# A change to a kernel

A Trainium2 kernel in Tile. Each change is traced through the code before it is run; then its result is given, and at the end why.

## The inputs

From the reference program:

~~~python
kernel_name = 'mk_flamingo_gated_d2_seqx_r4_34f6e3'
~~~

The reference program's inputs, by name, type and shape:

~~~text
x: float32 [4, 512, 512]
ctx_2048: float32 [4, 512, 512]
mask_BxSxS2_ff0: float32 [4, 512, 512]
g_xattn: float32 [2]
g_ffn: float32 [2]
L0_xattn_wq: float32 [512, 512]
L0_xattn_bq: float32 [512]
L0_xattn_wk: float32 [512, 512]
L0_xattn_bk: float32 [512]
L0_xattn_wv: float32 [512, 512]
L0_xattn_bv: float32 [512]
L0_xattn_wo: float32 [512, 512]
L0_xattn_bo: float32 [512]
L0_ffn_gate_up_packed: int32 [2816, 64]
L0_ffn_gate_up_scales: float16 [4, 2816]
L0_ffn_down_packed: int32 [512, 176]
L0_ffn_down_scales: float16 [11, 512]
L1_xattn_wq: float32 [512, 2048]
L1_xattn_wk: float32 [512, 512]
L1_xattn_wv: float32 [512, 512]
L1_xattn_wo: float32 [2048, 512]
L1_xattn_wk_ctx: float32 [512, 512]
L1_xattn_wv_ctx: float32 [512, 512]
L1_xattn_q_norm_w: float32 [128]
L1_xattn_k_norm_w: float32 [128]
L1_ffn_router_w: float32 [64, 512]
L1_ffn_w_gate: float32 [64, 512, 192]
L1_ffn_w_up: float32 [64, 512, 192]
L1_ffn_w_down: float32 [64, 192, 512]
~~~

## The kernel

This version passes the check below. Parts that the changes do not touch are left out, as marked.

~~~python
# ... lines 1 to 5 stand in the diff
import concourse.bass as bass
import concourse.tile as tile
from concourse import mybir, bass_isa
from concourse.bass_utils import run_bass_kernel_spmd
F32 = mybir.dt.float32
F16 = mybir.dt.float16
I32 = mybir.dt.int32
U16 = mybir.dt.uint16
AF = mybir.ActivationFunctionType
ALU = mybir.AluOpType
AX = mybir.AxisListType
PSUM = bass.MemoryType.PSUM
DRAM = bass.MemoryType.DRAM
P = 128
B, N, C = 4, 512, 512
NT = N // P
MAGIC = 12582912.0
EXP_MASK = 0x7F800000
ONE_BITS = 127 << 23
# ... lines 25 to 31 stand in the diff
        self.ctx, self.tc, self.nc, self.a = ctx, tc, tc.nc, a
        self.pre = ""
        self.newton_dve = False
        nc = self.nc
        self.const = ctx.enter_context(tc.tile_pool(name="const", bufs=1))
        self.dram = ctx.enter_context(tc.tile_pool(name="scratch", bufs=1, space=DRAM))
        c = self.const
        self.ident = c.tile([P, P], F32, name="ident")
        nc.sync.dma_start(out=self.ident, in_=a["c_ident"])
        self.ones = c.tile([P, P], F32, name="ones")
# ... lines 42 to 45 left out
        self.late = c
        d = self.dram
        self.qd = [d.tile([N, 16, P], F16, name=f"qd{b}") for b in range(B)]
        self.kd = [d.tile([N, 16, P], F16, name=f"kd{b}") for b in range(B)]
        self.vd = [d.tile([N, 2, C], F16, name=f"vd{b}") for b in range(B)]
        self.k1d = [d.tile([2 * N, 8 * P], F16, name=f"k1d{b}") for b in range(B)]
        self.v1d = [d.tile([2 * N, 8 * P], F16, name=f"v1d{b}") for b in range(B)]
        self.q1d = [d.tile([N, 4, 8 * P], F16, name=f"q1d{b}") for b in range(B)]
        self.x1d = d.tile([B * N, C], F32, name="x1d")
        self.x2d = d.tile([B * N, C], F32, name="x2d")
        self.xhd = d.tile([B * N + P, C + 64], F32, name="xhd")
        self.wgud = d.tile([22, P, 8 * P], F16, name="wgud")
        self.wdd = d.tile([11, P, 2, C], F16, name="wdd")
        self.vs0 = c.tile([P, B], F32, name="vs0")
        self.vs1 = c.tile([P, B], F32, name="vs1")
        self.vi1 = c.tile([P, B], F32, name="vi1")
        self.tg = c.tile([P, 4], F32, name="tg")
        nc.scalar.activation(self.tg, g, AF.Tanh)
    def rows(self, t, b, j):
        return t[(b * NT + j) * P : (b * NT + j + 1) * P, :]
# ... lines 66 to 80 left out
    def pow2_scale(self, v, pool, name, n=1, top=13):
# ... lines 82 to 87 left out
        nc.vector.reciprocal(d, s)
# ... lines 89 to 112 left out
    def split(self, x, hi, lo, eng="act"):
# ... lines 114 to 116 left out
        elif eng == "pool":
# ... lines 118 to 120 left out
        nc.vector.tensor_tensor(lo, x, hi, ALU.subtract)
    def load_pair(self, src, hi, lo, stage_pool, pool, name, k, n):
        nc = self.nc
        st = stage_pool.tile([P, k, n], F32, name="stage")
        nc.sync.dma_start(out=st, in_=src)
        am = self.sm.tile([P, 1], F32, name=self.pre + "lp_am")
        nc.vector.tensor_reduce(am, st, AX.XY, ALU.max, apply_absolute_value=True)
        mx = self.all_max(am, name)
        s, d = self.pow2_scale(mx, pool, name)
        nc.scalar.activation(hi, st, AF.Copy, scale=s)
        nc.vector.scalar_tensor_tensor(lo, st, s, hi, ALU.mult, ALU.subtract)
        mxk = pool.tile([P, 1], F32, name=name + "_mx")
        nc.gpsimd.tensor_scalar(mxk, mx, 1.0, 0.0, ALU.mult, ALU.add)
        return d, mxk
    def ln_stats(self, xs, pool, name):
        nc, n = self.nc, len(xs)
        st = self.sm.tile([P, n, 6], F32, name=self.pre + "ln_st")
        mv = pool.tile([P, n, 2], F32, name=name + "_mv")
        for j in range(n):
            nc.vector.bn_stats(st[:, j, :], xs[j])
            nc.vector.bn_aggr(mv[:, j, :], st[:, j, :])
        ve = self.sm.tile([P, n], F32, name=self.pre + "ln_ve")
        nc.gpsimd.tensor_scalar(ve, mv[:, :, 1], 1.0, 1e-5, ALU.mult, ALU.add)
        return mv, self.rsqrt(ve, n, pool, name + "_rstd")
    def quant(self, x, qm, hp):
        nc = self.nc
        am = self.sm.tile([P, 1], F32, name=self.pre + "q_am")
        nc.vector.tensor_reduce(am, x, AX.X, ALU.max, apply_absolute_value=True)
# ... lines 149 to 151 left out
        nc.vector.reciprocal(r, s)
# ... lines 153 to 156 left out
    def mm3(self, ps, a, b, start, stop):
        for i, (x, y) in enumerate(THREE):
            self.nc.tensor.matmul(ps, a(x), b(y), start=start and i == 0, stop=stop and i == 2)
    def open_l0(self, es):
        self.l0 = es.enter_context(self.tc.tile_pool(name="l0", bufs=1))
    def stage_a(self, es):
        nc, tc, a = self.nc, self.tc, self.a
        rows = self.rows
        E = es.enter_context
        self.sm = sm = E(tc.tile_pool(name="asm", bufs=4))
        wp = E(tc.tile_pool(name="aw", bufs=1))
        pj = E(tc.tile_pool(name="apj", bufs=1, space=PSUM))
        psw = E(tc.tile_pool(name="apw", bufs=1, space=PSUM))
        xp = E(tc.tile_pool(name="ax", bufs=5))
        ap_ = E(tc.tile_pool(name="aa", bufs=2))
        tp = E(tc.tile_pool(name="atmp", bufs=8))
        hp = E(tc.tile_pool(name="ah", bufs=3))
        es_ = ExitStack()
        stp = es_.enter_context(tc.tile_pool(name="ast", bufs=2))
        pairs = {}
        for nm in ("wk", "wv", "wkc", "wvc"):
            pairs[nm] = wp.tile([P, 2, 4, C], F16, name=nm + "p")
# ... lines 179 to 182 left out
        for i, t in enumerate((bq, bk, bv)):
            nc.vector.tensor_reduce(bmx[:, i : i + 1], t, AX.X, ALU.max, apply_absolute_value=True)
        nc.gpsimd.tensor_scalar(bq, bq, ISD, 0.0, ALU.mult, ALU.add)
        inv, mxw = {}, {}
        for nm, src in (("wk", "wkT"), ("wv", "wvT"), ("wkc", "L1wkc"), ("wvc", "L1wvc")):
            inv[nm], mxw[nm] = self.load_pair(
                a[src].rearrange("(k p) o -> p k o", p=P), pairs[nm][:, 0], pairs[nm][:, 1], stp, wp, "d" + nm, 4, C)
        qwq, swq, wqmx = self.quant_weight("wq", wp, stp, psw)
        self.qwo, swo, _ = self.quant_weight("wo", self.l0, stp, psw)
# ... lines 192 to 195 left out
        st = stp.tile([P, 4, C], F32, name="stage")
        nc.sync.dma_start(out=st, in_=a["L1wv"].rearrange("(k p) o -> p k o", p=P))
        am = self.sm.tile([P, 1], F32, name=self.pre + "lp_am")
        nc.vector.tensor_reduce(am, st, AX.XY, ALU.max, apply_absolute_value=True)
# ... lines 200 to 208 left out
        nc.vector.tensor_reduce(kmx, knw, AX.X, ALU.max, apply_absolute_value=True)
        ks, self.kw_inv = self.pow2_scale(kmx, self.late, "kws", top=-1)
        nc.vector.tensor_scalar(knw, knw, ks, None, ALU.mult)
        knb = knw.rearrange("p (a d) -> p a d", a=1).to_broadcast([P, 4, P])
        def prep(b):
            self.sm, self.pre = sm, "c"
            cs = []
            cam = self.sm.tile([P, NT], F32, name=self.pre + "cam")
            for j in range(NT):
                ct = xp.tile([P, C], F32, name="ct", bufs=4)
                nc.scalar.dma_start(out=ct, in_=rows(a["ctx"], b, j))
                nc.vector.tensor_reduce(cam[:, j : j + 1], ct, AX.X, ALU.max, apply_absolute_value=True)
                cs.append(ct)
            csc, cinv = self.pow2_scale(cam, ap_, "csc", NT)
            condT = ap_.tile([P, 2, 4, N], F16, name="condT")
            for j in range(NT):
                hl = hp.tile([P, 2, C], F16, name="hl")
                nc.scalar.activation(hl[:, 0], cs[j], AF.Copy, scale=csc[:, j : j + 1])
                nc.vector.scalar_tensor_tensor(hl[:, 1], cs[j], csc[:, j : j + 1], hl[:, 0], ALU.mult, ALU.subtract)
                nc.sync.dma_start_transpose(
                    condT[:, :, :, j * P : (j + 1) * P].rearrange("p s c n -> p (s c) n"),
                    hl.rearrange("p s c -> p (s c)"))
            cm = self.sm.tile([P, 1], F32, name=self.pre + "cm")
            nc.vector.tensor_reduce(cm, cam, AX.X, ALU.max)
            cmx = self.all_max(cm, "cmx")
            bnd = self.sm.tile([P, 3], F32, name=self.pre + "bnd")
            for i, nm in enumerate(("wk", "wv", "wvc")):
                t = self.sm.tile([P, 1], F32, name=self.pre + "bnd_t")
                nc.vector.scalar_tensor_tensor(t, cmx, 512.0, mxw[nm], ALU.mult, ALU.mult)
# ... lines 238 to 243 left out
            nc.vector.tensor_tensor(d, ek, eq, ALU.subtract)
# ... lines 245 to 251 left out
            nc.vector.reciprocal(na, pa)
            s2, i2 = self.pow2_scale(bnd[:, 1:3], ap_, "sv", 2)
            nc.vector.tensor_scalar(self.vs0[:, b : b + 1], s2[:, 0:1], 1.0, None, ALU.mult)
            nc.vector.tensor_scalar(self.vs1[:, b : b + 1], s2[:, 1:2], 1.0, None, ALU.mult)
# ... lines 256 to 259 left out
            nc.vector.tensor_scalar(bvs, bv, s2[:, 0:1], None, ALU.mult)
# ... lines 261 to 271 left out
        for b in range(B):
            condT, pa, bks, bvs, dk, dv, dk1, dv1 = nxt
            for j in range(NT):
# ... lines 275 to 287 left out
                st = ap_.tile([P, 16, 2, 2, 32], F16, name="stk", bufs=2)
# ... lines 289 to 307 left out
                if j % 2 == 0:
                    xs = []
                    for i in range(2):
                        xt = xp.tile([P, C], F32, name="xt", bufs=4)
                        nc.scalar.dma_start(out=xt, in_=rows(a["x"], b, j + i))
                        xs.append(xt)
                    mv, rstd = self.ln_stats(xs, ap_, "ln0")
                xh = tp.tile([P, C], F32, name="xh", bufs=2)
# ... lines 316 to 328 left out
                st = ap_.tile([P, 16, 2, 2, 32], F16, name="stq", bufs=2)
# ... lines 330 to 335 left out
    def quant_weight(self, nm, pool, stp, psp):
        nc, a = self.nc, self.a
        st = stp.tile([P, 4, C], F32, name="stage")
        nc.sync.dma_start(out=st, in_=a[nm].rearrange("(t p) c -> p t c", p=P))
        am = self.sm.tile([P, 4], F32, name=self.pre + "w_am")
        nc.vector.tensor_reduce(am, st, AX.X, ALU.max, apply_absolute_value=True)
# ... lines 342 to 357 left out
        mx = pool.tile([P, 1], F32, name=nm + "mx")
# ... lines 359 to 389 left out
    def open_b(self, es):
        tc = self.tc
        E = es.enter_context
# ... lines 393 to 398 left out
        self.psS = E(tc.tile_pool(name="bpsS", bufs=3, space=PSUM))
        self.psO = E(tc.tile_pool(name="bpsO", bufs=2, space=PSUM))
# ... lines 401 to 414 left out
    def attend0(self, b):
        nc, a, rows = self.nc, self.a, self.rows
        sm = self.bsm
        att, to, ho = self.batt, self.bt, self.bh
        V = att.tile([P, NT, 2, C], F16, name="V", bufs=1)
# ... lines 420 to 423 left out
        for np_ in range(2):
# ... lines 425 to 429 left out
            for hg in range(4):
                qS, kS = self.q_next, self.kS0[hg]
                pts = []
                for h4 in range(4):
# ... lines 434 to 437 left out
                    hd = hg * 4 + h4
                    if h4 % 2 == 0:
                        pt2 = self.bpt.tile([P, 2, 2, 2, NT, P], F16, name="pt")
                        hl2 = att.tile([P, 2, 2, 2, N], F16, name="phl")
                    hl = hl2[:, h4 % 2]
                    mx = sm.tile([P, 2], F32, name="bmx")
                    pf = [att.tile([P, N], F32, name="pf", bufs=5) for _ in range(2)]
                    for jj in range(2):
                        S = self.psS.tile([P, N], F32, name="S")
                        nc.tensor.matmul(S, qS[:, h4, bass.ts(jj, P)], kS[:, h4, :], start=True, stop=True)
                        nc.vector.tensor_tensor_reduce(pf[jj], S, mk[:, jj], 1.0, -3.0e38, ALU.add, ALU.max, mx[:, jj : jj + 1])
                    nm = sm.tile([P, 2], F32, name="bnm")
# ... lines 450 to 463 left out
                O = self.psO.tile([P, 2 * P], F32, name="O")
                for mb in range(NT):
                    for i, (sp, s2) in enumerate(THREE):
                        for h4 in range(4):
                            hd = hg * 4 + h4
# ... lines 469 to 475 left out
            for jj in range(2):
                j = np_ * 2 + jj
                xt = to.tile([P, C], F32, name="xr")
# ... lines 479 to 484 left out
                rs = sm.tile([P, 16], F32, name="brs")
# ... lines 486 to 503 left out
    def decode(self, es):
        nc, tc, a = self.nc, self.tc, self.a
        E = es.enter_context
        dp = E(tc.tile_pool(name="dec", bufs=2))
        d1 = E(tc.tile_pool(name="dec1", bufs=1))
        sm = self.sm = E(tc.tile_pool(name="decs", bufs=4))
        self.pre = "dc"
        inv = {}
        def scales(nm, src, n):
            sc = d1.tile([P, n], F16, name="sc" + nm)
# ... lines 514 to 516 left out
            mx = self.all_max(am, nm)
# ... lines 518 to 527 left out
            lo = d1.tile([P, n], F32, name="scl" + nm)
# ... lines 529 to 544 left out
        for t0 in range(0, 22, T2):
# ... lines 546 to 548 left out
            for t in range(t0, t0 + T2):
                hl = dp.tile([P, 2, C], F16, name="dhl")
# ... lines 551 to 558 left out
        self.sm, self.pre = sm, "dc"
        dh, dl = scales("d", a["ds"], 4 * 11)
        for t in range(4):
# ... lines 562 to 564 left out
            hl = dp.tile([P, 2, 11 * P], F16, name="dhld", bufs=1)
# ... lines 566 to 575 left out
        self.sm = sm
        dg, s = inv["g"]
        dd, _ = inv["d"]
        l = self.late
# ... lines 580 to 585 left out
    def open_f(self, es):
        tc = self.tc
        E = es.enter_context
        self.fx = E(tc.tile_pool(name="fx", bufs=5))
# ... lines 590 to 595 left out
    def norm_T(self, src, b, pre, xp, tp, xT_pool, bufs=1):
        nc = self.nc
        xT = xT_pool.tile([P, 2, 4, N], F16, name=pre + "xT", bufs=bufs)
        for j0 in range(0, NT, 2):
            xs = []
            for j in range(2):
                xt = xp.tile([P, C], F32, name=pre + "xs", bufs=3)
                nc.scalar.dma_start(out=xt, in_=self.rows(src, b, j0 + j))
                xs.append(xt)
            self.pre = pre
            mv, rstd = self.ln_stats(xs, self.sm, pre + "ln")
            rs = self.sm.tile([P, 2], F32, name=pre + "rs9")
            nc.gpsimd.tensor_scalar(rs, rstd, 512.0, 0.0, ALU.mult, ALU.add)
            for j in range(2):
                nc.vector.tensor_scalar(xs[j], xs[j], mv[:, j, 0:1], rs[:, j : j + 1], ALU.subtract, ALU.mult)
                hl = tp.tile([P, 2, C], F16, name=pre + "hl")
                self.split(xs[j], hl[:, 0], hl[:, 1], "pool")
                nc.sync.dma_start_transpose(
                    xT[:, :, :, bass.ts(j0 + j, P)].rearrange("p s c n -> p (s c) n"), hl.rearrange("p s c -> p (s c)"))
        return xT
    def ffn0(self, b):
        nc = self.nc
        sm = self.sm = self.fsm
        xT = self.norm_T(self.x1d, b, "f", self.fx, self.ft, self.ft)
        yield
        hs = []
        for i in range(11):
# ... lines 623 to 626 left out
            for u in range(2):
                p_ = self.fps.tile([P, N], F32, name=f"gu{u}")
                for k in range(4):
                    self.mm3(p_, lambda s: w[:, u, s, k, :], lambda s: xT[:, s, k, :], k == 0, k == 3)
                ps.append(p_)
            t = self.ft.tile([P, N], F32, name="th")
            nc.scalar.activation(t, ps[0], AF.Tanh, scale=self.f_g)
            nc.vector.scalar_tensor_tensor(t, t, 1.0, ps[0], ALU.add, ALU.mult)
            nc.vector.scalar_tensor_tensor(t, ps[1], 2.0 ** -50, t, ALU.mult, ALU.mult)
            h = self.fh.tile([P, 2, N], F16, name="h")
            self.split(t, h[:, 0], h[:, 1], "pool" if i % 2 else "act")
            hs.append(h)
            if b == 0:
                nc.scalar.dma_start(out=self.wdT[:, i], in_=self.wdd[i])
            yield
        for j in range(NT):
            y = self.fps.tile([P, C], F32, name=f"gu{j % 2}")
            for i in range(11):
                self.mm3(y, lambda s: hs[i][:, s, bass.ts(j, P)], lambda s: self.wdT[:, i, s, :], i == 0, i == 10)
            xr = self.fx.tile([P, C], F32, name="fxr", bufs=2)
            nc.scalar.dma_start(out=xr, in_=self.rows(self.x1d, b, j))
            junk = self.ft.tile([P, C], F32, name="th")
            ss = sm.tile([P, 1], F32, name="y_ss")
            nc.scalar.activation(junk, y, AF.Square, scale=self.f_y, accum_out=ss)
# ... lines 651 to 656 left out
            nc.vector.scalar_tensor_tensor(xr, y, r2, xr, ALU.mult, ALU.add)
            nc.scalar.dma_start(out=self.rows(self.x2d, b, j), in_=xr)
            yield
    def rope_tables(self, pool, nw, name, top):
# ... lines 661 to 663 left out
        nc.vector.tensor_reduce(m, w, AX.X, ALU.max, apply_absolute_value=True)
        s, d = self.pow2_scale(m, self.late, name, top=top)
        nc.vector.tensor_scalar(w, w, s, None, ALU.mult)
        A = pool.tile([P, NT, P], F32, name=name + "A")
        Bt = pool.tile([P, NT, P], F32, name=name + "B")
        nc.sync.dma_start(out=A, in_=a["c_cos"].rearrange("(j p) d -> p j d", p=P))
        nc.sync.dma_start(out=Bt, in_=a["c_sin"].rearrange("(j p) d -> p j d", p=P))
        bc = lambda x: x.rearrange("p (a d) -> p a d", a=1).to_broadcast([P, NT, x.shape[1]])
# ... lines 672 to 683 left out
    def open_c(self, es):
        self.newton_dve = True
        nc, tc, a = self.nc, self.tc, self.a
        E = es.enter_context
# ... lines 688 to 690 left out
        self.sm = self.csm
        self.pre = "C"
# ... lines 693 to 696 left out
        with tc.tile_pool(name="cst", bufs=2) as stp:
# ... lines 698 to 700 left out
            for g in range(4):
                d, _ = self.load_pair(w[g], self.wq1[:, 0, :, bass.ts(g, C)], self.wq1[:, 1, :, bass.ts(g, C)], stp, c, f"dq1{g}", 4, C)
                self.dq1.append(d)
                yield
                self.sm, self.pre = sm, "C"
            self.dk1, _ = self.load_pair(a["L1wk"].rearrange("(k p) o -> p k o", p=P), self.wk1[:, 0], self.wk1[:, 1], stp, c, "dk1", 4, C)
            self.dv1, _ = self.load_pair(a["L1wv"].rearrange("(k p) o -> p k o", p=P), self.wv1[:, 0], self.wv1[:, 1], stp, c, "dv1", 4, C)
        self.ct = E(tc.tile_pool(name="ct", bufs=2))
        self.qA, self.qB, self.qw_inv = self.rope_tables(c, a["qnw"], "qn", -1)
        self.kA, self.kB, _ = self.rope_tables(c, a["knw"], "kn", -1)
        nc.vector.tensor_scalar(self.qA, self.qA, 2.0 ** -18, None, ALU.mult)
        nc.vector.tensor_scalar(self.qB, self.qB, 2.0 ** -18, None, ALU.mult)
        self.sc1 = self.late.tile([P, 4], F32, name="sc1")
# ... lines 714 to 721 left out
        self.scn = self.late.tile([P, B * NT, 16], F32, name="scn")
        self.dkv = c.tile([P, 1], F32, name="dkv")
        nc.vector.tensor_scalar(self.dkv, self.dk1, 2.0 ** -9, None, ALU.mult)
        self.dvs = c.tile([P, B], F32, name="dvs")
        nc.vector.tensor_scalar(self.dvs, self.vs1, self.dv1, 2.0 ** -9, ALU.mult, ALU.mult)
    def qkv1(self, b):
        nc = self.nc
        self.sm = self.csm
        tp = self.ct
        xT = self.norm_T(self.x2d, b, "q", tp, tp, tp, 2)
        yield
        for j in range(NT):
            self.sm = self.csm
            ns = bass.ts(j, P)
            self.pre = "ck"
            ps = self.cps.tile([P, C], F32, name="k_ps")
            for k in range(4):
                self.mm3(ps, lambda s: xT[:, s, k, ns], lambda s: self.wk1[:, s, k, :], k == 0, k == 3)
# ... lines 740 to 742 left out
            self.k_rows(ps, self.dkv, 1.0, self.k1d[b][N + j * P : N + (j + 1) * P], tp, tp, table)
            ps = self.cps.tile([P, C], F32, name="v_ps", bufs=1)
            for k in range(4):
                self.mm3(ps, lambda s: xT[:, s, k, ns], lambda s: self.wv1[:, s, k, :], k == 0, k == 3)
            self.v_rows(ps, self.dvs[:, b : b + 1], self.v1d[b][N + j * P : N + (j + 1) * P], tp)
            self.pre = "cq"
            ss = self.sm.tile([P, 16], F32, name="q_ss")
            for g in range(4):
                ps = self.cps.tile([P, C], F32, name="q_ps")
                for k in range(4):
                    self.mm3(ps, lambda s: xT[:, s, k, ns], lambda s: self.wq1[:, s, k, bass.ts(g, C)], k == 0, k == 3)
                for h in range(4):
                    junk = tp.tile([P, P], F32, name="qjunk")
                    nc.scalar.activation(junk, ps[:, bass.ts(h, P)], AF.Square, accum_out=ss[:, g * 4 + h : g * 4 + h + 1])
# ... lines 757 to 762 left out
                nc.vector.tensor_tensor(qh[:, :, 1], t3, qh[:, :, 0], ALU.subtract)
                nc.scalar.dma_start(out=self.q1d[b][ns, g, :], in_=qh.rearrange("p h s d -> p (h s d)"))
# ... lines 765 to 768 left out
            for g in range(4):
                nc.vector.tensor_scalar(self.scn[:, b * NT + j, g * 4 : g * 4 + 4], r[:, g * 4 : g * 4 + 4], self.sc1[:, g : g + 1], None, ALU.mult)
            yield
    def open_d(self, es):
        nc, tc, a = self.nc, self.tc, self.a
        E = es.enter_context
        self.dw = E(tc.tile_pool(name="dw", bufs=1))
        self.dsm = E(tc.tile_pool(name="dsm", bufs=4))
        self.sm = self.dsm
        self.pre = "D"
        self.wo1 = self.dw.tile([P, 2, 16, C], F16, name="wo1")
        w = a["L1wo"].rearrange("(h p) o -> p h o", p=P)
        with tc.tile_pool(name="dst", bufs=2) as stp:
            am = self.sm.tile([P, 4], F32, name="wo_am")
            for i in range(4):
                st = stp.tile([P, 4, C], F32, name="stage")
                nc.sync.dma_start(out=st, in_=w[:, 4 * i : 4 * i + 4])
                nc.vector.tensor_reduce(am[:, i : i + 1], st, AX.XY, ALU.max, apply_absolute_value=True)
            m = self.sm.tile([P, 1], F32, name="wo_m")
            nc.vector.tensor_reduce(m, am, AX.X, ALU.max)
            s, dwo = self.pow2_scale(self.all_max(m, "wo"), self.dw, "wos")
            for i in range(4):
                st = stp.tile([P, 4, C], F32, name="stage")
                nc.sync.dma_start(out=st, in_=w[:, 4 * i : 4 * i + 4])
                hs = slice(4 * i, 4 * i + 4)
                nc.scalar.activation(self.wo1[:, 0, hs], st, AF.Copy, scale=s)
                nc.vector.scalar_tensor_tensor(self.wo1[:, 1, hs], st, s, self.wo1[:, 0, hs], ALU.mult, ALU.subtract)
        self.dyo = self.dw.tile([P, B], F32, name="dyo")
        nc.vector.tensor_scalar(self.dyo, self.vi1, dwo, self.tg[:, 1:2], ALU.mult, ALU.mult)
        self.nscn = self.dw.tile([P, B * NT, 16], F32, name="nscn")
        nc.vector.tensor_scalar(self.nscn, self.scn, -1.0, None, ALU.mult)
        self.cmask = self.dw.tile([P, P], F32, name="cmask")
        nc.sync.dma_start(out=self.cmask, in_=a["c_causal"])
        self.KTs, self.Vs = [None] * 4, [None] * 4
        self.dkv_ = E(tc.tile_pool(name="dkv", bufs=2))
        self.datt = E(tc.tile_pool(name="datt", bufs=3))
        self.dpt = E(tc.tile_pool(name="dpt", bufs=AHEAD + 1))
        self.do = E(tc.tile_pool(name="do", bufs=2))
# ... lines 807 to 893 stand in the diff
        l = E(tc.tile_pool(name="rw", bufs=1))
        self.rsm = E(tc.tile_pool(name="rsm", bufs=2))
        self.rx = E(tc.tile_pool(name="rx", bufs=2))
        self.rT = E(tc.tile_pool(name="rT", bufs=1))
        self.rwT = l.tile([P, 4, 64], F32, name="rwT")
        nc.sync.dma_start(out=self.rwT, in_=a["rwT"].rearrange("(k p) e -> p k e", p=P))
        self.iota = l.tile([P, P], F16, name="iota")
        nc.sync.dma_start(out=self.iota, in_=a["c_iota"])
        self.tri = l.tile([P, 2, P], F16, name="tri")
        nc.sync.dma_start(out=self.tri, in_=a["c_tri"].rearrange("s p m -> p s m"))
        self.tok1 = l.tile([P, B * NT + 1], F32, name="tok1")
        nc.sync.dma_start(out=self.tok1, in_=a["c_tok1"])
        self.e128 = l.tile([P, 64], F32, name="e128")
        nc.vector.tensor_scalar(self.e128, self.iota[:, 0:64], 128.0, None, ALU.mult)
        self.accm = l.tile([P, 64], F16, name="accm")
        nc.vector.memset(self.accm, 0.0)
        self.tokid = l.tile([P, 64], F32, name="tokid")
        nc.vector.memset(self.tokid, 0.0)
        z = l.tile([P, 64], F32, name="rzero")
        nc.vector.memset(z, 0.0)
        for c in range(9):
# ... lines 915 to 948 stand in the diff
        nc.vector.tensor_scalar(sc, ex, ri, None, ALU.mult)
        t8 = sm_(8, "r_t8")
        nc.vector.max(t8, sc)
        rp = sm_(64, "r_rp")
# ... lines 953 to 958 stand in the diff
        f = sm_(1, "r_f")
        nc.vector.reciprocal(f, s8)
# ... lines 961 to 976 stand in the diff
        di = sm_(8, "r_di", I32)
        nc.vector.tensor_scalar(di, d8, -1.0, None, ALU.add)
        pi = sm_(8, "r_pi", I32)
        nc.vector.tensor_scalar(pi, di, P - 1, None, ALU.bitwise_and)
        ei = sm_(8, "r_ei", I32)
        nc.vector.tensor_scalar(ei, di, 7, None, ALU.arith_shift_right)
# ... lines 983 to 1002 stand in the diff
        ew = E(tc.tile_pool(name="ew", bufs=6))
        ep = E(tc.tile_pool(name="ep", bufs=3))
        e1 = E(tc.tile_pool(name="e1", bufs=1))
        ps = E(tc.tile_pool(name="eps", bufs=2, space=PSUM))
        z = e1.tile([P, 64], F32, name="e_z")
        nc.vector.tensor_scalar(z, self.tokid, 0.0, self.tok1[:, B * NT : B * NT + 1], ALU.is_equal, ALU.mult)
        idx = e1.tile([P, 64], I32, name="e_idx")
        nc.vector.scalar_tensor_tensor(idx, self.tokid, -1.0, z, ALU.add, ALU.add)
        for e in range(64):
# ... lines 1012 to 1016 left out
            nc.gpsimd.indirect_dma_start(
                out=xg, out_offset=None, in_=self.xhd, in_offset=bass.IndirectOffsetOnAxis(ap=idx[:, e : e + 1], axis=0))
            T = ps.tile([P, C], F32, name="eT")
            for k in range(4):
                nc.tensor.transpose(T[:, bass.ts(k, P)], xg[:, bass.ts(k, P)], self.ident)
# ... lines 1022 to 1027 left out
            nc.scalar.activation(t, g[:, 0:192], AF.Tanh, scale=0.5)
# ... lines 1029 to 1034 left out
            hs = ep.tile([96, 2, P], F32, name="ehs")
            nc.vector.tensor_copy(hs, hT)
            y = ps.tile([P, C], F32, name="ey")
            for k in range(2):
                nc.tensor.matmul(y, hs[:, k, :], wd[:, k, :], start=k == 0, stop=k == 1)
            yo = ep.tile([P, C], F32, name="eyo")
            nc.scalar.activation(yo, y, AF.Copy, scale=xg[:, C + e : C + e + 1])
            nc.gpsimd.indirect_dma_start(
                out=self.x3d, out_offset=bass.IndirectOffsetOnAxis(ap=idx[:, e : e + 1], axis=0), in_=yo, in_offset=None,
                compute_op=ALU.add)
def host_inputs(i):
# ... lines 1046 to 1049 left out
    f["mask"] = i["mask_BxSxS2_ff0"].reshape(-1, N)
    f["g_xattn"], f["g_ffn"] = i["g_xattn"], i["g_ffn"]
    f["wq"], f["wo"] = i["L0_xattn_wq"], i["L0_xattn_wo"]
# ... lines 1053 to 1057 left out
    fr = np.outer(np.arange(N, dtype=np.float32), inv_freq).astype(np.float32)
    f["c_cos"] = np.concatenate([np.cos(fr), np.cos(fr)], -1).astype(np.float32)
    f["c_sin"] = np.concatenate([-np.sin(fr), np.sin(fr)], -1).astype(np.float32)
    f["c_causal"] = np.where(np.arange(P)[None, :] > np.arange(P)[:, None], -3.0e38, 0.0).astype(np.float32)
# ... lines 1062 to 1070 left out
    f["c_tok1"] = (np.arange(B * NT + 1)[None, :] * P + np.arange(P)[:, None] + 1).astype(np.float32)
# ... lines 1072 to 1074 left out
def merge(*streams):
    at = [[0, n, g] for g, n in streams]
    while at:
        s = min(at, key=lambda s: (s[0] + 1) / s[1])
        s[0] += 1
        if next(s[2], at) is at:
            at.remove(s)
def front(k):
    with ExitStack() as e0:
# ... lines 1084 to 1086 left out
        with ExitStack() as e1:
            k.open_f(e1)
            with ExitStack() as e2:
                k.open_b(e2)
                merge((k.attend0(0), 12))
                for b in range(1, B):
                    merge((k.attend0(b), 13), (k.ffn0(b - 1), 16))
            with ExitStack() as e2:
                merge((k.ffn0(B - 1), 16), (chain(k.open_c(e2), k.qkv1(0)), 9))
                for b in range(1, B):
                    merge((k.qkv1(b), 5))
def build(tc, a, out):
    with ExitStack() as es:
        k = K(es, tc, a)
        k.x3d = out
        front(k)
# ... lines 1103 to 1109 stand in the diff
    i = {k: np.asarray(v) for k, v in inputs.items()}
    f = host_inputs(i)
    names = list(f)
    nc = bacc.Bacc("TRN2", target_bir_lowering=False, num_devices=1)
    a = {n: nc.dram_tensor(n, f[n].shape, mybir.dt.from_np(f[n].dtype), kind="ExternalInput").ap() for n in names}
    out = nc.dram_tensor("out", (B * N + P, C), F32, kind="ExternalOutput").ap()
    with tile.TileContext(nc, schedule_with_timeline_sim=True) as tc:
        build(tc, a, out)
    r = run_bass_kernel_spmd(nc, [{n: f[n] for n in names}], core_ids=[0])
    return r.results[0]["out"][: B * N].reshape(B, N, C)
~~~

## The check

Each version is built for the chip and then run in the instruction-level simulator with its race detector on. The run must end, and the outputs must be finite and agree with the reference within bounds. A version can fail by a data race, a semaphore race, a deadlock, NaN or inf, wrong values, a read of memory that it has not written, or a refusal by the build. The simulator fills memory that was never written with NaN and refuses most reads of bytes that still belong to an earlier tile. Tile gives a tile its slot at its first write; tiles of one tag take their slots in the order in which the code first writes them, while other ready work may be reordered; a deadlock over slots is found when the kernel is built.

## Change 1, to the kernel above

~~~diff
--- before.py
+++ after.py
@@ -1,5 +1,7 @@
 import math
 from contextlib import ExitStack
+from collections import deque
+from functools import partial
 from itertools import chain
 import numpy as np
 import concourse.bacc as bacc
@@ -25,7 +27,8 @@
 LN2 = math.log(2.0)
 ISD = float(np.float32(1.0 / np.sqrt(32)))
 AHEAD = 2
-POOL_HEAD = 0
+WO_SLOT = 8
+POOL_HEAD = (0,)
 THREE = ((0, 0), (0, 1), (1, 0))
 class K:
     def __init__(self, ctx, tc, a):
@@ -807,87 +810,155 @@
         self.dx = E(tc.tile_pool(name="dx", bufs=2))
         self.dpsS = E(tc.tile_pool(name="dpsS", bufs=3, space=PSUM))
         self.dpsO = E(tc.tile_pool(name="dpsO", bufs=1, space=PSUM))
-    def attend1_all(self, done):
-        q = []
-        for b in range(B):
-            for j in range(NT):
-                for g in range(4):
-                    q.append((b, g, j, self.scores1(b, g, j)))
-                    if len(q) > AHEAD:
-                        self.values1(*q.pop(0), done)
-        for s in q:
-            self.values1(*s, done)
-    def scores1(self, b, g, j):
-        nc = self.nc
-        self.sm = self.dsm
-        self.pre = "d"
-        if j == 0:
-            KT = self.dkv_.tile([P, 2, 2 * N], F16, name="KT", bufs=5)
-            nc.sync.dma_start_transpose(KT, self.k1d[b][:, g * 256 : g * 256 + 256])
-            self.KTs[g] = KT
-        KT = self.KTs[g]
-        QT = self.dkv_.tile([P, 4, 2, P], F16, name="QT", bufs=4)
-        nc.sync.dma_start_transpose(QT.rearrange("p h s n -> p (h s) n"), self.q1d[b][bass.ts(j, P), g, :])
+    def attend1_all(self):
+        with self.tc.manual_schedule():
+            self.slots1()
+    def slots1(self):
+        nc = self.nc
+        self.sm, self.pre = self.dsm, "d"
+        steps = [(b, j, g) for b in range(B) for j in range(NT) for g in range(4)]
+        n = 4 * len(steps)
+        pv, wo, evac, routes = deque(), deque(), deque(), deque()
+        heads, pts, late = {}, {}, {}
+        self.QTs = {}
+        self.load1_keys(0, 0)
+        self.load1_queries(*steps[0])
+        k = 0
+        while k < n or pv or wo or evac or routes or late:
+            t, h = divmod(k, 4)
+            self.sm, self.pre, self.slot = self.dsm, "d", k
+            if k < n:
+                b, j, g = steps[t]
+                if h == 0:
+                    pts[t] = self.dpt.tile([P, NT + j + 1, 2, 4, P], F16, name="pt1", tag="pt1")
+                if h == 1:
+                    if t + 1 < len(steps):
+                        self.load1_queries(*steps[t + 1])
+                    if t + 1 < 4:
+                        self.load1_keys(0, t + 1)
+                    elif j == 3 and b + 1 < B:
+                        self.load1_keys(b + 1, g)
+                if h == 2 and t < 4:
+                    self.load1_values(0, g)
+                elif h == 2 and t > 4 and (t - 2) % 16 >= 12 and steps[t - 2][0] + 1 < B:
+                    self.load1_values(steps[t - 2][0] + 1, steps[t - 2][2])
+                S = self.scores1(b, j, g, h)
+            if 0 <= k - 2 < n:
+                self.probs1_lo(*heads.pop(k - 2))
+            if 0 <= k - 1 < n:
+                self.probs1_sum(heads[k - 1])
+            if evac:
+                evac.popleft()()
+            if 0 <= k - 1 < n:
+                self.probs1_hi(heads[k - 1])
+            if k < n:
+                heads[k] = self.exp1(b, j, g, h, S, pts[t])
+            for f in late.pop(k, ()):
+                f()
+            if (k - 7) % 4 == 0 and 0 <= (k - 7) // 4 < len(steps):
+                t0 = (k - 7) // 4
+                self.values1(*steps[t0], pts.pop(t0), k, pv, wo, evac, routes, late)
+            for _ in range(min(len(wo), WO_SLOT)):
+                wo.popleft()()
+            for _ in range(min(len(pv), -(-3 * (NT + 1 + steps[min(k, n - 1) // 4][1]) // 4) + 1)):
+                pv.popleft()()
+            if routes:
+                if next(routes[0], routes) is routes:
+                    routes.popleft()
+            k += 1
+    def load1_keys(self, b, g):
+        self.KTs[g] = self.dkv_.tile([P, 2, 2 * N], F16, name="KT", bufs=5)
+        self.nc.sync.dma_start_transpose(self.KTs[g], self.k1d[b][:, g * 256 : g * 256 + 256])
+    def load1_queries(self, b, j, g):
+        QT = self.dkv_.tile([P, 4, 2, P], F16, name="QT", bufs=3)
+        self.nc.sync.dma_start_transpose(QT.rearrange("p h s n -> p (h s) n"), self.q1d[b][bass.ts(j, P), g, :])
+        self.QTs[b, j, g] = QT
+    def load1_values(self, b, g):
+        V = self.dkv_.tile([P, 8, 2, P], F16, name="V1", bufs=5)
+        self.Vs[g] = V
+        self.nc.sync.dma_start(
+            out=V.rearrange("p m s d -> p m (s d)"),
+            in_=self.v1d[b].rearrange("(m p) x -> p m x", p=P)[:, :, g * 256 : g * 256 + 256])
+    def scores1(self, b, j, g, h):
+        KT, QT = self.KTs[g], self.QTs[b, j, g]
+        S = self.dpsS.tile([P, 2 * N], F32, name="S1")
+        for (m0, m1) in ((0, N), (N, N + (j + 1) * P)):
+            self.mm3(S[:, m0:m1], lambda s: QT[:, h, s, :], lambda s: KT[:, s, m0:m1], True, True)
+        return S
+    def exp1(self, b, j, g, h, S, pt):
+        nc = self.nc
         M = N + (j + 1) * P
+        mx = self.sm.tile([P, 2], F32, name="mx1")
+        nc.vector.tensor_reduce(mx[:, 0:1], S[:, : M - P], AX.X, ALU.max)
+        nc.vector.tensor_tensor_reduce(S[:, M - P : M], S[:, M - P : M], self.cmask, 1.0, -3.0e38, ALU.add, ALU.max, mx[:, 1:2])
+        nm = self.sm.tile([P, 1], F32, name="nm1")
+        hd = slice(g * 4 + h, g * 4 + h + 1)
+        nc.vector.tensor_scalar(nm, mx[:, 0:1], mx[:, 1:2], self.nscn[:, b * NT + j, hd], ALU.max, ALU.mult)
+        pf = self.datt.tile([P, 8, P], F32, name="pf1")
+        su = self.sm.tile([P, 1], F32, name="su1")
+        nc.scalar.activation(
+            pf.rearrange("p m n -> p (m n)")[:, :M], S[:, :M], AF.Exp, bias=nm, scale=self.scn[:, b * NT + j, hd], accum_out=su)
+        return [pt, NT + j + 1, h, pf, su]
+    def probs1_sum(self, head):
+        s2 = self.sm.tile([P, 1], F32, name="s21")
+        self.nc.gpsimd.tensor_scalar(s2, head[4], 2.0 ** -14, 0.0, ALU.mult, ALU.add)
+        rs = self.sm.tile([P, 1], F32, name="rs1")
+        self.nc.vector.reciprocal(rs, s2)
+        head[4] = rs
+    def probs1_hi(self, head):
+        nc = self.nc
+        pt, nb, h, pf, rs = head
+        hl = self.datt.tile([P, 8, 2, P], F16, name="phl1")
+        if h in POOL_HEAD:
+            nc.scalar.activation(pf[:, :nb], pf[:, :nb], AF.Copy, scale=rs)
+            nc.gpsimd.tensor_scalar(hl[:, :nb, 0], pf[:, :nb], 1.0, 0.0, ALU.mult, ALU.add)
+            nc.gpsimd.tensor_tensor(hl[:, :nb, 1], pf[:, :nb], hl[:, :nb, 0], ALU.subtract)
+        else:
+            nc.scalar.activation(hl[:, :nb, 0], pf[:, :nb], AF.Copy, scale=rs)
+        head.append(hl)
+    def probs1_lo(self, pt, nb, h, pf, rs, hl):
+        nc = self.nc
+        if h not in POOL_HEAD:
+            nc.vector.scalar_tensor_tensor(hl[:, :nb, 1], pf[:, :nb], rs, hl[:, :nb, 0], ALU.mult, ALU.subtract)
+        nc.sync.dma_start_transpose(
+            pt[:, :, :, h, :].rearrange("p m s n -> p (m s) n"), hl[:, :nb].rearrange("p m s n -> p (m s n)"))
+    def values1(self, b, j, g, pt, k, pv, wo, evac, routes, late):
+        nc = self.nc
         nb = NT + j + 1
-        pt = self.dpt.tile([P, nb, 2, 4, P], F16, name="pt1", tag="pt1")
-        for h in range(4):
-            sc = self.scn[:, b * NT + j, g * 4 + h : g * 4 + h + 1]
-            S = self.dpsS.tile([P, 2 * N], F32, name="S1")
-            for (m0, m1) in ((0, N), (N, M)):
-                self.mm3(S[:, m0:m1], lambda s: QT[:, h, s, :], lambda s: KT[:, s, m0:m1], True, True)
-            mx = self.sm.tile([P, 2], F32, name="mx1")
-            nc.vector.tensor_reduce(mx[:, 0:1], S[:, : M - P], AX.X, ALU.max)
-            nc.vector.tensor_tensor_reduce(S[:, M - P : M], S[:, M - P : M], self.cmask, 1.0, -3.0e38, ALU.add, ALU.max, mx[:, 1:2])
-            nm = self.sm.tile([P, 1], F32, name="nm1")
-            nc.vector.tensor_scalar(nm, mx[:, 0:1], mx[:, 1:2], self.nscn[:, b * NT + j, g * 4 + h : g * 4 + h + 1], ALU.max, ALU.mult)
-            pf = self.datt.tile([P, 8, P], F32, name="pf1")
-            su = self.sm.tile([P, 1], F32, name="su1")
-            nc.scalar.activation(pf.rearrange("p m n -> p (m n)")[:, :M], S[:, :M], AF.Exp, bias=nm, scale=sc, accum_out=su)
-            s2 = self.sm.tile([P, 1], F32, name="s21")
-            nc.gpsimd.tensor_scalar(s2, su, 2.0 ** -14, 0.0, ALU.mult, ALU.add)
-            rs = self.sm.tile([P, 1], F32, name="rs1")
-            nc.vector.reciprocal(rs, s2)
-            hl = self.datt.tile([P, 8, 2, P], F16, name="phl1", bufs=4)
-            nc.scalar.activation(hl[:, :nb, 0], pf[:, :nb], AF.Copy, scale=rs)
-            if h == POOL_HEAD:
-                nc.scalar.activation(pf[:, :nb], pf[:, :nb], AF.Copy, scale=rs)
-                nc.gpsimd.tensor_tensor(hl[:, :nb, 1], pf[:, :nb], hl[:, :nb, 0], ALU.subtract)
-            else:
-                nc.vector.scalar_tensor_tensor(hl[:, :nb, 1], pf[:, :nb], rs, hl[:, :nb, 0], ALU.mult, ALU.subtract)
-            nc.sync.dma_start_transpose(
-                pt[:, :nb, :, h, :].rearrange("p m s n -> p (m s) n"), hl[:, :nb].rearrange("p m s n -> p (m s n)"))
-        return pt
-    def values1(self, b, g, j, pt, done):
-        nc = self.nc
-        nb = NT + j + 1
-        if j == 0:
-            V = self.dkv_.tile([P, 8, 2, P], F16, name="V1", bufs=5)
-            self.Vs[g] = V
-            nc.scalar.dma_start(
-                out=V.rearrange("p m s d -> p m (s d)"),
-                in_=self.v1d[b].rearrange("(m p) x -> p m x", p=P)[:, :, g * 256 : g * 256 + 256])
         if g == 0:
             self.O = self.do.tile([P, 2, 16, P], F16, name="Oh")
         V, O = self.Vs[g], self.O
         hs = slice(4 * g, 4 * g + 4)
-        Op = self.dpsO.tile([P, 4 * P], F32, name="Op")
-        for mb in range(nb):
-            self.mm3(Op, lambda s: V[:, mb, s, :], lambda s: pt[:, mb, s].rearrange("p h n -> p (h n)"), mb == 0, mb == nb - 1)
-        of = self.do.tile([P, 4, P], F32, name="of")
-        nc.scalar.activation(of, Op.rearrange("p (h n) -> p h n", n=P), AF.Copy, scale=2.0 ** -14)
-        nc.gpsimd.tensor_scalar(O[:, 0, hs], of, 1.0, 0.0, ALU.mult, ALU.add)
-        nc.vector.tensor_tensor(O[:, 1, hs], of, O[:, 0, hs], ALU.subtract)
-        if g < 3:
-            return
-        y = self.dpsO.tile([P, C], F32, name="rT")
-        for hd in range(16):
-            self.mm3(y, lambda s: O[:, s, hd, :], lambda s: self.wo1[:, s, hd, :], hd == 0, hd == 15)
-        xr = self.dx.tile([P, C], F32, name="dxr")
-        nc.scalar.dma_start(out=xr, in_=self.rows(self.x2d, b, j))
-        nc.vector.scalar_tensor_tensor(xr, y, self.dyo[:, b : b + 1], xr, ALU.mult, ALU.add)
-        nc.scalar.dma_start(out=self.rows(self.x3d, b, j), in_=xr)
-        done(b, j, xr)
+        st = {}
+        def mm(mb, x, y):
+            if mb == 0 and x == y == 0:
+                st["o"] = self.dpsO.tile([P, 4 * P], F32, name="Op")
+            nc.tensor.matmul(
+                st["o"], V[:, mb, x, :], pt[:, mb, y].rearrange("p h n -> p (h n)"),
+                start=mb == 0 and x == y == 0, stop=mb == nb - 1 and x == 1)
+            if mb == nb - 1 and x == 1:
+                evac.append(out)
+        def out():
+            of = self.do.tile([P, 4, P], F32, name="of")
+            nc.scalar.activation(of, st["o"].rearrange("p (h n) -> p h n", n=P), AF.Copy, scale=2.0 ** -14)
+            nc.gpsimd.tensor_scalar(O[:, 0, hs], of, 1.0, 0.0, ALU.mult, ALU.add)
+            now = self.slot
+            def lo():
+                nc.vector.tensor_tensor(O[:, 1, hs], of, O[:, 0, hs], ALU.subtract)
+                if g == 3:
+                    late.setdefault(now + 3, []).append(project)
+            late.setdefault(now + 1, []).append(lo)
+        def project():
+            xr = self.dx.tile([P, C], F32, name="dxr")
+            nc.sync.dma_start(out=xr, in_=self.rows(self.x2d, b, j))
+            def mmo(hd, x, y):
+                if hd == 0 and x == y == 0:
+                    st["y"] = self.dpsO.tile([P, C], F32, name="rT")
+                nc.tensor.matmul(st["y"], O[:, x, hd, :], self.wo1[:, y, hd, :], start=hd == 0 and x == y == 0, stop=hd == 15 and x == 1)
+                if hd == 15 and x == 1:
+                    routes.append(self.route(b, j, st["y"], xr))
+            wo.extend(partial(mmo, hd, x, y) for hd in range(16) for x, y in THREE)
+        pv.extend(partial(mm, mb, x, y) for mb in range(nb) for x, y in THREE)
     def open_r(self, es):
         nc, tc, a = self.nc, self.tc, self.a
         E = es.enter_context
@@ -915,34 +986,41 @@
             nc.scalar.dma_start(out=self.xhd[B * N :, bass.ts(c, 64)], in_=z)
             if c < 8:
                 nc.scalar.dma_start(out=self.x3d[B * N :, bass.ts(c, 64)], in_=z)
-    def route(self, b, j, xt, pool):
-        nc = self.nc
-        sm, self.sm = self.sm, self.rsm
+    def route(self, b, j, y, xt):
+        nc = self.nc
         i = b * NT + j
         sm_ = lambda n, name, dt=F32: self.rsm.tile([P, n], dt, name=name)
+        pool = self.dpsO
+        yield
+        self.sm, self.pre = self.rsm, "r"
+        nc.vector.scalar_tensor_tensor(xt, y, self.dyo[:, b : b + 1], xt, ALU.mult, ALU.add)
         st = sm_(6, "r_st")
         nc.vector.bn_stats(st, xt)
         mv = sm_(2, "r_mv")
         nc.vector.bn_aggr(mv, st)
         ve = sm_(1, "r_ve")
-        nc.gpsimd.tensor_scalar(ve, mv[:, 1:2], 1.0, 1e-5, ALU.mult, ALU.add)
-        self.pre = "r"
+        nc.vector.tensor_scalar(ve, mv[:, 1:2], 1e-5, None, ALU.add)
         rstd = self.rsqrt(ve, 1, self.rsm, "r_rstd")
+        yield
+        nc.sync.dma_start(out=self.rows(self.x3d, b, j), in_=xt)
         xh = self.rx.tile([P, C + 64], F32, name="rxh")
         nc.vector.tensor_scalar(xh[:, :C], xt, mv[:, 0:1], rstd, ALU.subtract, ALU.mult)
         T = pool.tile([P, C], F32, name="rT")
         for k in range(4):
             nc.tensor.transpose(T[:, bass.ts(k, P)], xh[:, bass.ts(k, P)], self.ident)
+        yield
         xT = self.rT.tile([P, 4, P], F32, name="rxT")
         nc.scalar.copy(xT, T.rearrange("p (k n) -> p k n", n=P))
         L = pool.tile([P, 64], F32, name="rT")
         for k in range(4):
             nc.tensor.matmul(L, xT[:, k, :], self.rwT[:, k, :], start=k == 0, stop=k == 3)
+        yield
         mx = sm_(1, "r_mx")
         nc.vector.tensor_reduce(mx, L, AX.X, ALU.max, negate=True)
         ex = sm_(64, "r_ex")
         su = sm_(1, "r_su")
         nc.scalar.activation(ex, L, AF.Exp, bias=mx, accum_out=su)
+        yield
         ri = sm_(1, "r_ri")
         nc.vector.reciprocal(ri, su)
         sc = sm_(64, "r_sc")
@@ -953,6 +1031,9 @@
         nc.vector.match_replace(rp, t8, sc, -1.0)
         m16 = sm_(64, "r_m16", F16)
         nc.vector.tensor_scalar(m16, rp, 0.0, None, ALU.is_lt)
+        R = pool.tile([P, 64], F32, name="rT")
+        nc.tensor.matmul(R, self.tri[:, 0, :], m16, start=True, stop=False)
+        nc.tensor.matmul(R, self.tri[:, 1, :], self.accm, start=False, stop=True)
         s8 = sm_(1, "r_s8")
         nc.vector.tensor_reduce(s8, t8, AX.X, ALU.add)
         nc.vector.tensor_scalar(s8, s8, 1e-20, None, ALU.add)
@@ -961,16 +1042,13 @@
         nc.vector.tensor_scalar(f, f, self.tg[:, 3:4], 0.5, ALU.mult, ALU.mult)
         wf = sm_(64, "r_wf")
         nc.vector.scalar_tensor_tensor(wf, rp, 0.0, sc, ALU.is_lt, ALU.mult)
+        yield
         nc.scalar.activation(xh[:, C:], wf, AF.Copy, scale=f)
-        nc.scalar.dma_start(out=self.rows(self.xhd, b, j), in_=xh)
-        R = pool.tile([P, 64], F32, name="rT")
-        nc.tensor.matmul(R, self.tri[:, 0, :], m16, start=True, stop=False)
-        nc.tensor.matmul(R, self.tri[:, 1, :], self.accm, start=False, stop=True)
-        nc.vector.tensor_tensor(self.accm, self.accm, m16, ALU.add)
+        D2 = sm_(64, "r_D2")
+        nc.vector.tensor_tensor(D2, R, self.e128, ALU.add)
         D = sm_(64, "r_D")
         nc.vector.scalar_tensor_tensor(D, R, float(P), m16, ALU.is_le, ALU.mult)
-        D2 = sm_(64, "r_D2")
-        nc.vector.tensor_tensor(D2, R, self.e128, ALU.add)
+        nc.vector.tensor_tensor(self.accm, self.accm, m16, ALU.add)
         nc.vector.tensor_tensor(D, D, D2, ALU.mult)
         d8 = sm_(8, "r_d8")
         nc.vector.max(d8, D)
@@ -983,20 +1061,21 @@
         pe = self.rsm.tile([P, 2, 8], F16, name="r_pe")
         nc.vector.tensor_copy(pe[:, 0], pi)
         nc.vector.tensor_copy(pe[:, 1], ei)
+        yield
+        nc.sync.dma_start(out=self.rows(self.xhd, b, j), in_=xh)
         bc = lambda t, n: t.rearrange("p (a e) -> p a e", a=1).to_broadcast([P, 8, n])
         bk = lambda t, n: t.rearrange("p (k a) -> p k a", a=1).to_broadcast([P, 8, n])
         Bm = self.rsm.tile([P, 8, P], F16, name="r_B", bufs=1)
         nc.vector.tensor_tensor(Bm, bc(self.iota, P), bk(pe[:, 0], P), ALU.is_equal)
+        yield
         r = self.rsm.tile([P, 8, 64], F16, name="r_R", bufs=1)
         nc.vector.tensor_tensor(r, bc(self.iota[:, 0:64], 64), bk(pe[:, 1], 64), ALU.is_equal)
         nc.vector.tensor_scalar(r, r, self.tok1[:, i : i + 1], None, ALU.mult)
         W = pool.tile([P, 64], F32, name="rT")
         for k in range(8):
             nc.tensor.matmul(W, Bm[:, k], r[:, k], start=k == 0, stop=k == 7)
+        yield
         nc.vector.tensor_tensor(self.tokid, self.tokid, W, ALU.add)
-        self.sm = sm
-    def route_D(self, b, j, xt):
-        self.route(b, j, xt, self.dpsO)
     def experts(self, es):
         nc, tc, a = self.nc, self.tc, self.a
         E = es.enter_context
@@ -1103,7 +1182,7 @@
         k.open_r(es)
         with ExitStack() as e2:
             k.open_d(e2)
-            k.attend1_all(k.route_D)
+            k.attend1_all()
         with ExitStack() as e2:
             k.experts(e2)
 def kernel(**inputs):
~~~

### Trace

1. The diff, hunk by hunk.
- Imports `deque` and `partial`; `WO_SLOT = 8`; `POOL_HEAD` becomes a tuple.
- `attend1_all` now runs `slots1` inside `self.tc.manual_schedule()`. Each slot k issues one head's scores plus pieces of older work from the queues `pv`, `wo`, `evac`, `routes`, `late`.
- Loads move to `load1_keys` (tag KT, 5 buffers), `load1_queries` (QT, 3), `load1_values` (V1, 5).
- `phl1` goes from 4 buffers to the default 3 of `datt`.
- `values1` queues matmuls into `Op` (PSUM, one buffer) and, for g == 3, into `y` under tag `rT` (one buffer).
- `route` becomes a generator; `T`, `L`, `R`, `W` all use tag `rT` of `dpsO`. `R` moves earlier; `D2` moves before `D`; `ve` moves to VectorE.
- The callback `route_D` goes.

2. PSUM space. `S1` is 1024 fp32, which is 4096 B or two banks; three buffers take 6 banks. `Op` and `rT` take one each. The sum is 8 of 8, unchanged.

3. Operand legality. GpSimd gets `su`, `pf`, `hl`, `of` and `O`, all SBUF. The Trainium skill (PSUM) bars GpSimd from PSUM; `Op` is read by `nc.scalar.activation` and `y` by VectorE. `D2` reads `R` and `e128`, so only one tensor input is in PSUM. This closes.

4. Do the short-lived head tiles fit? Head k writes `pf1` at slot k, `phl1` at k+1, and both are last read by k+2, before slot k+2's new writes in code order. Three buffers hold them. `su1` is read at k+1 and `rs1` at k+2, with four buffers. This closes.

5. V lookup. `load1_values` replaces `self.Vs[g]` for step t-2 at slot 4t+2. `values1(t-2)` ran at 4(t-2)+7 = 4t-1 and captured V in its closure. The old tile is still the one used, so this closes.

6. KT lookup. Does the same care hold for keys? At h == 1 the line is `elif j == 3 and b + 1 < B: self.load1_keys(b + 1, g)`, with b, j, g taken from `steps[t]`, the step in progress. It replaces `self.KTs[g]`. Later in that slot `scores1(b, j, g, h)` reads `KT, QT = self.KTs[g], ...`. At t = 12 (b=0, j=3, g=0), slot 48 uses batch 0's keys; slots 49, 50 and 51 use batch 1's. The same happens for every g of j = 3 in b = 0, 1, 2. Three of four heads there get another batch's keys: finite, wrong numbers, if the run gets that far.

7. Trips of `pv`. A step pushes 3·(4+j+1) matmuls at slot 4·t0+7. The rate is `ceil(3·(5+j)/4)+1` for the j of slot k's step: 5, 6, 7, 7 for j = 0, 1, 2, 3. First trip: t0 = 0 pushes 15 at slot 7, and slots 7, 8, 9 take 5 each. Middle trip: t0 = 13 pushes 24 at slot 59, taken 7, 7, 7, 3 and finished at 62.

8. The batch edge. t0 = 14 pushes 24 at 63: 7 there, then slots 64 to 66 belong to step 16 (j = 0), 5 each. That is 22, so 2 remain. t0 = 15 pushes 24 at 67: slot 67 takes 2 old and 3 new, and 68 to 70 take 5 each, leaving 6. At 71 another 15 arrive from t0 = 16; 71 takes 5 and 72 takes the last one. So the group of b=0, j=3, g=3 ends at slot 72, three slots later than without the rate drop.

9. Does the mixed slot 67 hang on `Op`? The new `Op` matmul is coded before the old one's `out`, which comes in slot 68. It needs the old tile released by ScalarE. On ScalarE, what precedes that read needs only scores and work from slots 67 and before, whose scores precede the stalled matmul on TensorE. With orders kept per engine this makes no cycle.

10. From that end to `rT`. `out` runs at 73, `lo` at 74, and `late.setdefault(now + 3, ...)` places `project` at 76. The 48 matmuls into `y` go 8 per slot over 76 to 81. The last appends the route in slot 81, and the first `next` is in the same slot. `route` has nine yields: start, rstd, T, L, exp, wf, pe, Bm, W. Call 2 is slot 82, T is 83, L 84, exp 85, R 86, pe 87, Bm 88, W 89, and the tokid add is 90.

11. The next projection. t0 = 16 has 11 left after 72: 5, 5, then 1 at 75. t0 = 17, pushed at 75, gets 4, 5, 5, 1 and ends at 78. t0 = 18, pushed at 79, gets 5, 6, 4 and ends at 81. t0 = 19 is pushed at 83, where step 20 has j = 1 and rate 6: 6, 6, 3, ending at 85. Its `out` is at 86 and its `project` at 89.

12. Slot 89 therefore holds both. The loop pops `wo` before it advances `routes[0]`. The new `y` is first written by 8 matmuls; then call 9 of the older route issues the matmuls into `W`. Both have tag `rT` with one slot. The earlier occupant `R` was last read at 87, so `y` gets the slot. `W` must wait until `y` is released.

13. Can `y` be released? Its other 40 matmuls come in slots 90 to 94, behind `W` in the TensorE order that `manual_schedule()` fixes as written. Its reader, `scalar_tensor_tensor(xt, y, ...)`, comes after them in the next route. The Trainium skill (TensorE) says matmuls start and complete in program order and only LDWEIGHTS is pulled ahead, so the engine does not lift them past `W`. The cycle is `W` → release of `y` → rest of `y` → `W`.

14. Is the collision peculiar to the edge? For j = 2 of b = 0 the group ends at 53, `project` is at 57, and the route covers 62 to 71; the next projection at 76 is clear. The late j = 3 projection followed by the unlagged j = 0 one closes the gap to 13 slots, against 14 from first `wo` matmul to the tokid add. The pattern repeats at the next two batch edges.

15. Weighing. Two faults stand: the replaced keys (certain wrong values if the run finishes) and the single `rT` slot taken by `y` before `W`. The second is a cycle over slots in a fixed order, found while building, so it is met before any number is compared. The remaining doubt is whether the manual schedule may move later `y` matmuls ahead of `W`; the name and purpose say no, and then the forecast would fall to wrong values. The forecast is a deadlock.

Verdict before the run: it deadlocks (chance of passing: 3 in 100).

### Result

The version deadlocked.

~~~text
DeadlockException: Deadlock detected!
Tile rT_19622 (needed by I-19623, InstMatmult from kernel.py::1076) is waiting for a slot of tag 'rT' (without tag= or offset=, a tile's tag is its name) of pool 'dpsO' (bufs=1); all of that tag's slots are held by rT_19604.
If the tiles on a line above must be live at the same time, raise bufs= for their tag or give some of them another tag.
  line 1195, in kernel: with tile.TileContext(nc, schedule_with_timeline_sim=True) as tc:
~~~

## Trying a fix

Steps 12 and 13: `rT_19622`, needed by I-19623 at line 1076, is `W`; holder `rT_19604` is the next `y`. One repair is to keep `wo` from opening `y` while a route is unfinished. Step 6's replaced keys can be mended by lookup by batch and group.

~~~diff
--- before.py
+++ after.py
@@ -821,5 +821,5 @@
         pv, wo, evac, routes = deque(), deque(), deque(), deque()
         heads, pts, late = {}, {}, {}
-        self.QTs = {}
+        self.QTs, self.KTs = {}, {}
         self.load1_keys(0, 0)
         self.load1_queries(*steps[0])
@@ -859,5 +859,5 @@
                 t0 = (k - 7) // 4
                 self.values1(*steps[t0], pts.pop(t0), k, pv, wo, evac, routes, late)
-            for _ in range(min(len(wo), WO_SLOT)):
+            for _ in range(0 if routes else min(len(wo), WO_SLOT)):
                 wo.popleft()()
             for _ in range(min(len(pv), -(-3 * (NT + 1 + steps[min(k, n - 1) // 4][1]) // 4) + 1)):
@@ -868,6 +868,6 @@
             k += 1
     def load1_keys(self, b, g):
-        self.KTs[g] = self.dkv_.tile([P, 2, 2 * N], F16, name="KT", bufs=5)
-        self.nc.sync.dma_start_transpose(self.KTs[g], self.k1d[b][:, g * 256 : g * 256 + 256])
+        self.KTs[b, g] = self.dkv_.tile([P, 2, 2 * N], F16, name="KT", bufs=5)
+        self.nc.sync.dma_start_transpose(self.KTs[b, g], self.k1d[b][:, g * 256 : g * 256 + 256])
     def load1_queries(self, b, j, g):
         QT = self.dkv_.tile([P, 4, 2, P], F16, name="QT", bufs=3)
@@ -881,5 +881,5 @@
             in_=self.v1d[b].rearrange("(m p) x -> p m x", p=P)[:, :, g * 256 : g * 256 + 256])
     def scores1(self, b, j, g, h):
-        KT, QT = self.KTs[g], self.QTs[b, j, g]
+        KT, QT = self.KTs[b, g], self.QTs[b, j, g]
         S = self.dpsS.tile([P, 2 * N], F32, name="S1")
         for (m0, m1) in ((0, N), (N, N + (j + 1) * P)):
~~~

The tokid add and the removal of the route both fall in slot 90, so `y` opens at 91. Its 48 matmuls fill six slots, and the route ends 14 slots after `y` opens, inside the 16-slot period, so no backlog grows. Five `KT` buffers hold four live keys and one new one. `O` is read by slot 96, before its buffer is needed again. The remaining risk is a fault hidden in left-out lines or in manual ordering. Chance of passing: 77 in 100.

The patched version passed the check.

The patched version ends and its values agree with the reference, with both mends in place; it was not run on a chip. The patch cures the deadlock. No run tested the key lookup alone, so the code, not a run, shows the fault it mends. What is given up is overlap: at a batch edge `y` opens at slot 91 instead of 89. By the code, moving the `load1_keys(b + 1, g)` call to h == 3, after `scores1`, would be another mend for the keys. After `scores1` at h == 1 it would not be one, since heads 2 and 3 would still read the replaced `self.KTs[g]`.

## Why change 1 failed

The rule comes from the code and the message: where a tag has one slot and the order is kept as written, no use of the tile that holds the slot may stand behind the first write of the next tile of that tag, on the same engine or through data. A new chain may open its tile between two tiles of an older chain only if its own uses do not have to wait for the older chain's next write. Here the other 40 matmuls into `y` stand behind `W` on TensorE.

In the kernel before the change `y` was read before `done(b, j, xr)`, and a route ran whole before the next `y`.

On a chip. The build stops while the instructions are being ordered, so no program exists and nothing reaches a chip.

The trace in hindsight. The cause was the right one. Step 12 decided it, on the slot counts of steps 10 and 11, which recount correctly.

Step 8 is false in one count. It says "three slots later than without the rate drop"; at 7 per slot the group pushed at 67 would end at 70, so 72 is two later. The end at 72 itself is right, and the later counts stand.

The result settles step 15's doubt: the later `y` matmuls are not moved ahead of `W`.

The second fault, keys replaced for three of four heads at j = 3, follows from the code in step 6. No run showed it, since the build stopped first; the patched version does not have it.

To carry over. When work under a hand-fixed order is spread over slots and several queues share a one-buffer tag, count the slots from the first write of one chain to its last use of that tag. Compare that with the start of the next chain, especially where the per-slot rate changes at a batch edge.
